# A change to a kernel

A Trainium2 kernel in Tile for eight cores. Each change is traced through the code before it is run; then its result is given, and at the end why.

## The inputs

From the reference program:

~~~python
kernel_name = 'mk_conv_preact_d2_conv_nchw16_0fffe8'
~~~

The reference program's inputs, by name, type and shape, before any split over the cores:

~~~text
x: bfloat16 [32, 16, 256, 256]
L0_conv_weight_int8: bfloat16 [16, 16, 3, 3]
L0_conv_scale_weight: bfloat16 [16]
L0_conv_bias: bfloat16 [16]
L1_conv_w_real: bfloat16 [16, 16, 3, 3]
L1_conv_w_imag: bfloat16 [16, 16, 3, 3]
L1_conv_b_real: bfloat16 [16]
L1_conv_b_imag: bfloat16 [16]
~~~

## The kernel

This version passes the check below. Parts that the changes do not touch are left out, as marked.

~~~python
import numpy as np
import ml_dtypes
from concourse import mybir
from concourse.libnrt import PhysicalAddress, get_dma_mask_from_physical, logical_to_physical_core_id
BF = mybir.dt.bfloat16
F16 = mybir.dt.float16
F32 = mybir.dt.float32
ALU = mybir.AluOpType
ACT = mybir.ActivationFunctionType
AX = mybir.AxisListType
TH = 2 * np.pi / 256
EPS = 1e-5
def input_shard_spec():
    return {"x": (("core_a", "core_b", "hbm"), None, None, None)}
def _constants():
# ... lines 16 to 22 left out
    m = np.arange(256)
    iv = np.zeros((128, 2, 256))
    cv = np.full(128, 2.0)
    cv[0] = 1
    cw = np.full(128, 2.0)
    cw[127] = 1
    iv[:, 0] = cv[:, None] / 256 * np.cos(TH * np.outer(v, m + 0.5))
    iv[:, 1] = -cw[:, None] / 256 * np.sin(TH * np.outer(v + 1, m + 0.5))
    n = np.arange(256).reshape(64, 4)
    eye = np.eye(16)
    cs, sn = np.cos(TH * n), np.sin(TH * n)
    mt = np.zeros((2, 4, 16, 32, 4, 16))
    for n4 in range(4):
        for b in range(32):
            C, S = cs[b, n4], sn[b, n4]
            mt[0, n4, :, b, 0] = eye
            mt[1, n4, :, b, 1] = eye
            mt[0, n4, :, b, 2] = eye * C
            mt[1, n4, :, b, 2] = -eye * S
# ... lines 42 to 56 stand in the diff
            a[0, ri, :, :, ri, n4] = eye[:, None, :]
            a[1, ri, :, :, ri, n4] = cs[:, n4][None, :, None] * eye[:, None, :]
            a[2, ri, :, :, ri, n4] = sn[:, n4][None, :, None] * eye[:, None, :]
    a = a.reshape(96, 64 * 128)
    e = np.zeros((64, 2, 128))
    e[0, 0], e[1, 0] = np.cos(TH * v / 2), np.sin(TH * v / 2)
    e[0, 1], e[1, 1] = -np.sin(TH * (v + 1) / 2), np.cos(TH * (v + 1) / 2)
    e = e.reshape(64, 256)
    bf = lambda z: np.ascontiguousarray(z).astype(ml_dtypes.bfloat16)
    c["fi"] = bf(np.concatenate([fw.reshape(128, 256), iv.reshape(128, 512)], 1))
    c["mt"], c["f"], c["a"], c["e"] = bf(mt), bf(f), bf(a), bf(e)
    ch = p % 16
    grp = ((ch[:, None] // 2) == (ch[None, :] // 2)).astype(np.float64)
    ri = p // 64
    re = (ri == 0).astype(np.float64)
    N = 2 * 65536.0
    misc = np.zeros((128, 128 + 12))
# ... lines 74 to 86 left out
    for dh in range(3):
        for q in range(128):
            mk[q, dh, hi[q] + 2 - dh] = 1
    dm = np.zeros((128, 64))
    dm[p, p % 64] = 1
    bs = np.zeros((128, 6, 16))
# ... lines 93 to 96 left out
def kernel(tc, ins, outs):
    nc = tc.nc
    x, out = ins["x"], outs[0]
    C = _constants()
    dconst = {k: nc.inline_tensor(v, name="cst_" + k) for k, v in C.items()}
    V, A, P, T = nc.vector, nc.scalar, nc.gpsimd, nc.tensor
    def pool(name, bufs=1):
        return ctx.enter_context(tc.sbuf_pool(name=name, bufs=bufs))
    def ppool(name, bufs=1):
        return ctx.enter_context(tc.psum_pool(name=name, bufs=bufs))
    from contextlib import ExitStack
    with ExitStack() as ctx:
        cst = pool("cst")
        big = pool("big", 1)
        qp = pool("q", 1)
        tp = pool("t", 1)
        zp = pool("z", 2)
        zbp = pool("zb", 1)
# ... lines 115 to 123 stand in the diff
            return ops.tile([128, 512], F32, name="o")
        setup = ExitStack()
        su = setup.enter_context(tc.sbuf_pool(name="su", bufs=1))
        xs = []
        for s in range(4):
            xt = big.tile([128, 64 * 132], BF, name="big%d" % s)
            xs.append(xt)
        xv = [t[:, 0:8192].rearrange("p (b w) -> p b w", b=32) for t in xs]
        m32 = cst.tile([128, 140], F32, name="m32")
        m32b = su.tile([128, 256], F32, name="m32b")
# ... lines 134 to 140 stand in the diff
        b0 = cst.tile([16, 1], BF, name="b0")
        wr = su.tile([16, 144], BF, name="wr")
# ... lines 143 to 173 stand in the diff
        msk = [m32[:, 128 + i : 129 + i] for i in range(4)]
        reM, imM = m32[:, 132:133], m32[:, 133:134]
        wgt = m32[:, 134:137]
        sgn = m32[:, 137:138]
        REP = m32b[0:16, 128:256]
        Gb = bfm[:, 0:128]
        IDb = bfm[:, 128:256]
        TM = bfm[:, 256:274].rearrange("p (d r) -> p d r", d=3)
        dmask = bfm[:, 274:338]
# ... lines 183 to 251 stand in the diff
        T.matmul(sp[:, 0:8], G0, ssq[:].rearrange("p s h -> p (s h)"), start=True, stop=True)
        N0 = 2 * 65536.0
        V.tensor_scalar(out=mean, in0=gsum[:], scalar1=1 / N0, scalar2=None, op0=ALU.mult)
        V.tensor_tensor(out=am, in0=mean, in1=mean, op=ALU.mult)
        V.tensor_reduce(out=ex2, in_=sp[:, 0:8].rearrange("p (s h) -> p s h", h=2), axis=AX.X, op=ALU.add)
        V.scalar_tensor_tensor(out=ex2, in0=ex2, scalar=1 / N0, in1=am, op0=ALU.mult, op1=ALU.subtract)
# ... lines 258 to 266 stand in the diff
        V.tensor_tensor(out=t0[:, 0:4], in0=t0[:, 0:4], in1=t0[:, 4:8], op=ALU.max)
        V.tensor_tensor(out=t0[:, 0:4], in0=t0[:, 0:4], in1=rstd, op=ALU.mult)
# ... lines 269 to 274 stand in the diff
            cc.wait_inc(recv, 16, acquire=[every[:]])
        em = cst.tile([128, 1], F32, name="em")
        V.tensor_reduce(out=em[:], in_=every[:].rearrange("p r f -> p (r f)"), axis=AX.X, op=ALU.max)
        ep = xtile()
        T.transpose(ep[0:1, 0:128], em[:], ID)
        g1 = cst.tile([1, 1], F32, name="g1")
        V.tensor_reduce(out=g1[:], in_=ep[0:1, 0:128], axis=AX.X, op=ALU.max)
        on = cst.tile([1, 128], F32, name="on")
        V.memset(on[:], 1.0)
        ep2 = xtile()
        T.matmul(ep2[:, 0:1], on[:], g1[:], start=True, stop=True)
        sc = cst.tile([128, 1], F32, name="sc")
        rsc = cst.tile([128, 1], F32, name="rsc")
        V.tensor_scalar(out=sc[:], in0=ep2[:, 0:1], scalar1=1 / 128.0, scalar2=None, op0=ALU.mult)
        V.reciprocal(out=rsc[:], in_=sc[:])
        qa = cst.tile([128, 4], F32, name="qa")
        qb = cst.tile([128, 4], F32, name="qb")
        V.tensor_scalar(out=qa[:], in0=rstd, scalar1=rsc[:], scalar2=None, op0=ALU.mult)
        V.tensor_tensor(out=qb[:], in0=qa[:], in1=mean, op=ALU.mult)
        V.tensor_scalar(out=qb[:], in0=qb[:], scalar1=-1.0, scalar2=1536.0, op0=ALU.mult, op1=ALU.add)
        rid = cst.tile([128, 64], BF, name="rid")
        for h in range(2):
            q = slice(64 * h, 64 * h + 64)
            V.tensor_scalar(out=rid[q], in0=IDb[q, q], scalar1=rsc[q], scalar2=None, op0=ALU.mult)
        beta = cst.tile([128, 1], F32, name="beta")
        V.tensor_tensor(out=beta[:], in0=b128[:], in1=rsc[:], op=ALU.mult)
        bet2 = cst.tile([128, 3], F32, name="bet2")
        bb = cst.tile([128, 2], F32, name="bb")
        V.tensor_copy(out=bb[:, 0:1], in_=beta[:])
        V.tensor_tensor(out=bb[:, 1:2], in0=beta[:], in1=beta[:], op=ALU.mult)
        bp2 = xtile()
        T.matmul(bp2[:, 0:2], G0, bb[:], start=True, stop=True)
        V.tensor_scalar(out=bet2[:, 0:2], in0=bp2[:, 0:2], scalar1=1 / 16.0, scalar2=None, op0=ALU.mult)
        V.tensor_scalar(out=bet2[:, 2:3], in0=beta[:], scalar1=2.0, scalar2=None, op0=ALU.mult)
# ... lines 309 to 396 stand in the diff
        for qt in qbuf + qedge:
            V.memset(qt[:, :, 0:1], 0)
            V.memset(qt[:, :, 257:258], 0)
        dum = cst.tile([128, 512], BF, name="dum")
        bp = {}
        def quant(dst, src, n, s, name):
            t = tp.tile([128, 4, 256], F16, name="t")[:, 0:n]
            V.tensor_scalar(out=t, in0=src, scalar1=qa[:, s : s + 1], scalar2=qb[:, s : s + 1], op0=ALU.mult, op1=ALU.add)
            V.tensor_scalar(out=t, in0=t, scalar1=1663.0, scalar2=1409.0, op0=ALU.min, op1=ALU.max)
            V.tensor_scalar(out=dst[:, :, 1:257], in0=t, scalar1=1536.0, scalar2=None, op0=ALU.subtract)
        def quant_chunk(s, c):
# ... lines 408 to 424 stand in the diff
            blocks = [(4 * u, 1, 6, 0), (4 * u + 1, 0, 6, 3), (4 * u + 2, 0, 6, 7), (4 * u + 3, 0, 5, 11), (4 * u - 1, 5, 6, 0), (4 * u + 4, 0, 1, 15)]
            for h in range(2):
                for hb, r0, r1, n0 in blocks:
                    if hb < 0 or hb > 31:
                        continue
                    q = qbuf[(hb // 4) % 4]
                    for dw in range(3):
                        for t in range(2):
                            g = slice(64 * t, 64 * t + 64)
                            mm(t, h, n0, n0 + r1 - r0, q[g, hb % 4, 128 * h + dw : 128 * h + dw + 128], tt[g, dw, r0:r1, :].rearrange("p r o -> p (r o)"))
                for b in range(4):
                    for t in range(2):
                        g = slice(64 * t, 64 * t + 64)
                        mm(t, h, 4 * b, 4 * b + 4, xv[s][g, 4 * u + b, 128 * h : 128 * h + 128], rid[g])
            if u in (0, 7):
                e = 0 if u == 0 else 1
                for h in range(2):
                    for dw in range(3):
                        mm(1 - e, h, 15 * e, 15 * e + 1, qedge[s % 2][:, e, 128 * h + dw : 128 * h + dw + 128], tx[:, e, dw])
            zt = zp.tile([128, 2, 2, 256], BF, name="z")
            zb = zbp.tile([128, 2, 256], BF, name="zb")
            A.copy(out=zb[:], in_=cvb[:, :, 1])
            V.tensor_tensor(out=zt[:, 0], in0=cvb[:, :, 0], in1=zb[:], op=ALU.add)
            V.tensor_tensor(out=zt[:, 1], in0=cvb[:, :, 0], in1=zb[:], op=ALU.subtract)
# ... lines 449 to 473 stand in the diff
            c5 = sm.tile([128, 2], F32, name="c5")
# ... lines 475 to 481 stand in the diff
            V.tensor_tensor(out=e2[:, 2:3], in0=e2[:, 1:2], in1=e2[:, 1:2], op=ALU.mult)
            V.tensor_tensor(out=e2[:, 2:3], in0=e2[:, 0:1], in1=e2[:, 2:3], op=ALU.subtract)
            V.tensor_scalar(out=e2[:, 2:3], in0=e2[:, 2:3], scalar1=0.0, scalar2=s2[:], op0=ALU.max, op1=ALU.mult)
            V.tensor_scalar(out=e2[:, 2:3], in0=e2[:, 2:3], scalar1=EPS, scalar2=None, op0=ALU.add)
            A.activation(out=e2[:, 3:4], in_=e2[:, 2:3], func=ACT.Sqrt)
            V.reciprocal(out=e2[:, 4:5], in_=e2[:, 3:4])
            V.tensor_tensor(out=e2[:, 5:6], in0=e2[:, 1:2], in1=beta[:], op=ALU.subtract)
            V.tensor_scalar(out=e2[:, 6:7], in0=e2[:, 5:6], scalar1=e2[:, 4:5], scalar2=256.0, op0=ALU.mult, op1=ALU.mult)
            V.tensor_tensor(out=e2[:, 7:8], in0=e2[:, 6:7], in1=reM, op=ALU.mult)
            S["rstd"] = e2[:, 4:5]
            sb = sm.tile([128, 2], F32, name="sb")
            V.tensor_tensor(out=sb[:, 0:1], in0=e2[:, 1:2], in1=sc[:], op=ALU.mult)
            V.tensor_scalar(out=sb[:, 1:2], in0=e2[:, 5:6], scalar1=256.0, scalar2=reM, op0=ALU.mult, op1=ALU.mult)
            S["bias"] = sb[:, 0:1]
# ... lines 496 to 511 stand in the diff
            V.tensor_copy(out=ct[:, 0], in_=cp[:, 0:129])
            A.activation(out=ct[:, 1], in_=cp[:, 0:129], func=ACT.Identity, scale=sgn)
# ... lines 514 to 531 stand in the diff
            xh = bp["xh"].tile([128, 4, 132], BF, name="xh")
            pos = 8 * (h % 8) + 4 * (h // 8)
            V.tensor_scalar(out=xh[:, :, 0:131], in0=S["X"][:, pos : pos + 4, 0:131], scalar1=S["rstd"], scalar2=None, op0=ALU.mult)
            for ri in range(2):
                q = slice(64 * ri, 64 * ri + 64)
                V.copy_predicated(
                    out=wt[q, 4 * h : 4 * h + 4, 1 + 3 * ri].rearrange("p b n o -> p b (n o)"),
                    mask=dmask8[q].unsqueeze(1).to_broadcast([64, 4, 64]),
                    data=S["dg"][q, 4 * h : 4 * h + 4].unsqueeze(2).to_broadcast([64, 4, 64]),
                )
            return ys, xh
        def mix(s, h, ys, xh):
            S = state[s]
            for b in range(4):
                bb = 4 * h + b
                for w in (-1, 0, 1, 2):
                    l = xh[:, b, 1 + w : 129 + w]
                    if w == -1:
                        o, r = ys[:, 0, :, b], wt[:, bb, 0]
                    elif w == 2:
                        o, r = ys[:, 1, :, b], wt[:, bb, 5]
                    else:
                        o, r = ys[:, :, :, b], wt[:, bb, 1 + 2 * w : 3 + 2 * w]
                    T.matmul(o, l, r, start=False, stop=(b == 3 and w == 2), skip_group_check=True)
            sl = h % 2
            if sl == 0:
                S["Y"] = bp["y"].tile([128, 2, 4, 8, 16], BF, name="y")
            o = S["Y"][:].rearrange("p r n i o -> p (r n) i o")[:, :, 4 * sl : 4 * sl + 4]
            i = ys[:].rearrange("p r n i o -> p (r n) i o")
            if sl == 0:
                V.tensor_copy(out=o, in_=i)
            else:
                A.copy(out=o, in_=i)
        def irfft(s, k, half, Y):
            S = state[s]
            if half == 0:
                S["ost"] = bp["ost"].tile([128, 4, 256], BF, name="ost")
            ost = S["ost"]
            o = otile()
            for r in range(2):
                for ri in range(2):
                    T.matmul(o[:, 256 * r : 256 * r + 256], Y[:, ri, 2 * half + r].rearrange("p i o -> p (i o)"), iv[:, ri], start=(ri == 0), stop=(ri == 1))
            A.activation(out=ost[:, 2 * half : 2 * half + 2], in_=o[:].rearrange("p (r m) -> p r m", r=2), func=ACT.Identity, scale=sc[:], bias=S["bias"])
            if half == 1:
                send(s, k, ost)
        def send(s, k, ost):
            rec = bp["rec"].tile([128, 7, 1024], BF, name="rec")
            def dst(rank):
                return out[4 * rank + s].rearrange("o (k i r) w -> k i o (r w)", k=8, i=8)[k]
            with tc.collective(replica_groups=[list(range(8))], shared_outs=[rec[:]], sems=1, stream="r%d" % ((8 * s + k) % 3), alternate_barrier_sems=True) as cc:
                (sem,) = cc.sems
                for arm in tc.SwitchCoreId([mybir.EngineType.Pool, mybir.EngineType.SP]):
# ... lines 584 to 587 left out
                    if r == 0:
                        cc.wait_entry_barrier(synchronizes=[])
                        cc.wait_inc(sem, 56, acquire=[rec[:]])
                        for q in range(7):
                            nc.sync.dma_start(out=dst(q + 1), in_=rec[:, q])
                        nc.sync.dma_start(out=dst(0), in_=ost[:].rearrange("p r w -> p (r w)"))
# ... lines 594 to 599 left out
                    else:
                        oth = [0, 1, 2, 3, 8, 9, 10, 11]
                        j = ((arm.pa.phys % 4) - (tgt % 4)) % 4
                        use = oth
# ... lines 604 to 638 stand in the diff
~~~

## The check

Each version is built for the chip and then run in the instruction-level simulator with its race detector on. The run must end, and the outputs must be finite and agree with the reference within bounds. A version can fail by a data race, a semaphore race, a deadlock, NaN or inf, wrong values, a read of memory that it has not written, or a refusal by the build. The simulator fills memory that was never written with NaN and refuses most reads of bytes that still belong to an earlier tile. Tile gives a tile its slot at its first write; tiles of one tag take their slots in the order in which the code first writes them, while other ready work may be reordered; a deadlock over slots is found when the kernel is built.

## Change 1, to the kernel above

~~~diff
--- before.py
+++ after.py
@@ -42,15 +42,19 @@
             mt[0, n4, :, b, 3] = eye * S
             mt[1, n4, :, b, 3] = eye * C
     mt = mt.reshape(128, 32 * 64) / 256
-    f = np.zeros((2, 4, 16, 2, 64, 16))
-    for g in range(2):
-        a = np.arange(64) + 64 * g
-        C = np.cos(TH * a)[None, :, None] * eye[:, None, :]
-        S = np.sin(TH * a)[None, :, None] * eye[:, None, :]
-        O = np.ones(64)[None, :, None] * eye[:, None, :]
-        f[g, 0, :, 0], f[g, 1, :, 0], f[g, 2, :, 0] = -C, -S, -O
-        f[g, 0, :, 1], f[g, 1, :, 1], f[g, 3, :, 1] = S, -C, -O
-    f = f.reshape(128, 2 * 64 * 16)
+    f = np.zeros((2, 4, 16, 128, 16))
+    a = np.arange(128)
+    C = np.cos(TH * a)[None, :, None] * eye[:, None, :]
+    S = np.sin(TH * a)[None, :, None] * eye[:, None, :]
+    O = np.ones(128)[None, :, None] * eye[:, None, :]
+    f[0, 0], f[0, 1], f[0, 2] = -C, -S, -O
+    f[1, 0], f[1, 1], f[1, 3] = S, -C, -O
+    f = f.reshape(128, 128 * 16)
+    z = np.zeros((16, 3, 256))
+    z[np.arange(16), :, 128 + np.arange(16)] = 1
+    z[np.arange(16), 1, 192 + np.arange(16)] = 1
+    z[np.arange(16), 2, 192 + np.arange(16)] = -1
+    c["z"] = z.reshape(16, 768).astype(ml_dtypes.bfloat16)
     a = np.zeros((3, 2, 16, 64, 2, 4, 16))
     for ri in range(2):
         for n4 in range(4):
@@ -115,9 +119,10 @@
         sm = pool("sm", 2)
         cvp = ppool("cv", 1)
         xps = ppool("xps", 2)
-        yps = ppool("yps", 2)
         ops = ppool("ops", 2)
-        cvb = cvp.tile([128, 2, 2, 256], F32, name="cvb")
+        early = ExitStack()
+        cve = early.enter_context(tc.psum_pool(name="cve", bufs=1))
+        cvbs = [cvp.tile([128, 2, 2, 256], F32, name="cvb"), cve.tile([128, 2, 2, 256], F32, name="cvb2")]
         def xtile():
             return xps.tile([128, 512], F32, name="xp")
         def otile():
@@ -134,7 +139,7 @@
         bfm = cst.tile([128, 434], BF, name="bfm")
         fi = cst.tile([128, 768], BF, name="fi")
         mt = cst.tile([128, 32, 64], BF, name="mt")
-        ft = cst.tile([128, 2, 64, 16], BF, name="ft")
+        ft = cst.tile([128, 128, 16], BF, name="ft")
         et = cst.tile([64, 2, 128], BF, name="et")
         w0 = su.tile([16, 144], BF, name="w0")
         sw = cst.tile([16, 1], BF, name="sw")
@@ -143,31 +148,34 @@
         wi = su.tile([16, 144], BF, name="wi")
         bri = cst.tile([64, 16], BF, name="bri")
         at = su.tile([96, 64, 128], BF, name="at")
-        V.memset(bri[:], 0)
+        zc = su.tile([16, 3, 256], BF, name="zc")
         D = nc.sync
+        def load(s, parts):
+            src = x[s].rearrange("c (t b i) w -> t i c b w", t=2, i=4)
+            w = 32 // parts
+            for h in range(parts):
+                for i in range(8):
+                    (D, A)[i % 2 if s == 0 else 0].dma_start(out=xv[s][16 * i : 16 * i + 16, w * h : w * h + w], in_=src[i // 4, i % 4][:, w * h : w * h + w])
+        load(0, 2)
+        P.dma_start(out=wr[:], in_=ins["L1_conv_w_real"].rearrange("o c h w -> o (c h w)"))
+        P.dma_start(out=wi[:], in_=ins["L1_conv_w_imag"].rearrange("o c h w -> o (c h w)"))
+        P.dma_start(out=w0[:], in_=ins["L0_conv_weight_int8"].rearrange("o c h w -> o (c h w)"))
+        P.dma_start(out=sw[:], in_=ins["L0_conv_scale_weight"].rearrange("(o u) -> o u", u=1))
+        P.dma_start(out=b0[:], in_=ins["L0_conv_bias"].rearrange("(o u) -> o u", u=1))
+        P.memset(bri[:], 0)
+        P.dma_start(out=bri[0:1, :], in_=ins["L1_conv_b_real"].rearrange("(u o) -> u o", u=1))
+        P.dma_start(out=bri[1:2, :], in_=ins["L1_conv_b_imag"].rearrange("(u o) -> u o", u=1))
         D.dma_start(out=bfm[:], in_=dconst["bfm"][:, :])
-        for s in range(4):
-            src = x[s].rearrange("c (t b i) w -> t i c b w", t=2, i=4)
-            nh = 2 if s in (0, 3) else 1
-            for h in range(nh):
-                w = 32 // nh
-                for i in range(8):
-                    (P if s == 0 and h == 1 else D).dma_start(out=xv[s][16 * i : 16 * i + 16, w * h : w * h + w], in_=src[i // 4, i % 4][:, w * h : w * h + w])
-            if s == 0:
-                D.dma_start(out=w0[:], in_=ins["L0_conv_weight_int8"].rearrange("o c h w -> o (c h w)"))
-                D.dma_start(out=sw[:], in_=ins["L0_conv_scale_weight"].rearrange("(o u) -> o u", u=1))
-                D.dma_start(out=b0[:], in_=ins["L0_conv_bias"].rearrange("(o u) -> o u", u=1))
-                D.dma_start(out=m32[:], in_=dconst["m32"][:, :])
-                D.dma_start(out=m32b[:], in_=dconst["m32b"][:, :])
-        D.dma_start(out=wr[:], in_=ins["L1_conv_w_real"].rearrange("o c h w -> o (c h w)"))
-        D.dma_start(out=wi[:], in_=ins["L1_conv_w_imag"].rearrange("o c h w -> o (c h w)"))
-        D.dma_start(out=bri[0:1, :], in_=ins["L1_conv_b_real"].rearrange("(u o) -> u o", u=1))
-        D.dma_start(out=bri[1:2, :], in_=ins["L1_conv_b_imag"].rearrange("(u o) -> u o", u=1))
+        D.dma_start(out=zc[:].rearrange("c k w -> c (k w)"), in_=dconst["z"][:, :])
+        load(1, 2)
+        load(2, 1)
+        D.dma_start(out=m32[:], in_=dconst["m32"][:, :])
+        D.dma_start(out=m32b[:], in_=dconst["m32b"][:, :])
+        load(3, 1)
+        D.dma_start(out=at[:].rearrange("p b k -> p (b k)"), in_=dconst["a"][:, :])
         D.dma_start(out=fi[:], in_=dconst["fi"][:, :])
-        for j in range(4):
-            D.dma_start(out=at[:, 16 * j : 16 * j + 16].rearrange("p b k -> p (b k)"), in_=dconst["a"][:, 2048 * j : 2048 * j + 2048])
         D.dma_start(out=mt[:].rearrange("p b k -> p (b k)"), in_=dconst["mt"][:, :])
-        D.dma_start(out=ft[:].rearrange("p r n o -> p (r n o)"), in_=dconst["f"][:, :])
+        D.dma_start(out=ft[:].rearrange("p n o -> p (n o)"), in_=dconst["f"][:, :])
         D.dma_start(out=et[:].rearrange("p r v -> p (r v)"), in_=dconst["e"][:, :])
         G0 = m32[:, 0:128]
         ID = m32b[:, 0:128]
@@ -183,69 +191,111 @@
         bsel = bfm[0:96, 338:434]
         fw = fi[:, 0:256].rearrange("p (r q v) -> p r q v", r=2, q=2)
         iv = fi[:, 256:768].rearrange("p (r v) -> p r v", r=2)
-        wrep = su.tile([16, 9, 8, 16], BF, name="wrep")
-        for i in range(8):
-            V.tensor_copy(out=wrep[:, :, i, :], in_=w0[:].rearrange("o (c k) -> o k c", k=9))
-        swf = cst.tile([16, 1], F32, name="swf")
-        b0f = cst.tile([16, 1], F32, name="b0f")
-        V.tensor_copy(out=swf[:], in_=sw[:])
-        V.tensor_copy(out=b0f[:], in_=b0[:])
-        dsw = cst.tile([16, 16], BF, name="dsw")
-        V.tensor_scalar(out=dsw[:], in0=IDb[0:16, 0:16], scalar1=swf[:], scalar2=None, op0=ALU.mult)
-        vps = xtile()
-        for k in range(9):
-            T.matmul(vps[:, 16 * k : 16 * k + 16], wrep[:, k].rearrange("o i c -> o (i c)"), dsw[:], start=(k == 0), stop=True, skip_group_check=True)
-        vw = su.tile([128, 3, 3, 16], BF, name="vw")
-        V.tensor_copy(out=vw[:].rearrange("p a b o -> p (a b o)"), in_=vps[:, 0:144])
-        tt = cst.tile([128, 3, 6, 16], BF, name="tt")
-        ttmp = su.tile([128, 3, 6, 16], BF, name="ttmp")
-        for dh in range(3):
-            dst = tt if dh == 0 else ttmp
-            for dw in range(3):
-                V.tensor_tensor(
-                    out=dst[:, dw],
-                    in0=vw[:, dh, dw].unsqueeze(1).to_broadcast([128, 6, 16]),
-                    in1=TM[:, dh].unsqueeze(2).to_broadcast([128, 6, 16]),
-                    op=ALU.mult,
-                )
-            if dh:
-                V.tensor_tensor(out=tt[:], in0=tt[:], in1=ttmp[:], op=ALU.add)
-        tx = cst.tile([128, 2, 3, 16], BF, name="tx")
-        V.memset(tx[:].rearrange("p a d o -> p (a d o)"), 0)
-        V.tensor_copy(out=tx[0:64, 0], in_=tt[0:64, :, 5, :])
-        V.tensor_copy(out=tx[64:128, 1], in_=tt[64:128, :, 0, :])
-        bps = xtile()
-        T.matmul(bps[:, 0:1], REP, b0f[:], start=True, stop=True)
-        b128 = cst.tile([128, 1], F32, name="b128")
-        V.tensor_copy(out=b128[:], in_=bps[:, 0:1])
+        wf = [su.tile([16, 16, 3, 3], F32, name="wf%d" % i) for i in range(2)]
+        P.tensor_copy(out=wf[0][:].rearrange("c o h w -> c (o h w)"), in_=wr[:])
+        P.tensor_copy(out=wf[1][:].rearrange("c o h w -> c (o h w)"), in_=wi[:])
+        ev = su.tile([16, 3, 2, 3, 16], F32, name="ev")
+        tmp = su.tile([16, 3, 16], F32, name="evt")
+        tm2 = su.tile([16, 3, 16], F32, name="evt2")
+        ch, sh = float(np.cos(TH / 2)), float(np.sin(TH / 2))
+        for dv in (-1, 0, 1):
+            R = wf[0][:, :, :, 1 - dv].rearrange("c o h -> c h o")
+            I = wf[1][:, :, :, 1 - dv].rearrange("c o h -> c h o")
+            j = dv + 1
+            if dv == 0:
+                P.tensor_copy(out=ev[:, j, 0], in_=R)
+                P.tensor_copy(out=ev[:, j, 1], in_=I)
+            else:
+                P.tensor_scalar(out=tmp[:], in0=I, scalar1=-sh * dv, scalar2=None, op0=ALU.mult)
+                P.tensor_scalar(out=tm2[:], in0=R, scalar1=ch, scalar2=None, op0=ALU.mult)
+                P.tensor_tensor(out=ev[:, j, 0], in0=tm2[:], in1=tmp[:], op=ALU.add)
+                P.tensor_scalar(out=tmp[:], in0=R, scalar1=sh * dv, scalar2=None, op0=ALU.mult)
+                P.tensor_scalar(out=tm2[:], in0=I, scalar1=ch, scalar2=None, op0=ALU.mult)
+                P.tensor_tensor(out=ev[:, j, 1], in0=tm2[:], in1=tmp[:], op=ALU.add)
+        bs = su.tile([16, 3, 3, 2, 16], F32, name="bs")
+        for j in range(3):
+            P.tensor_copy(out=bs[:, 0, j], in_=ev[:, j, :, 1])
+            P.tensor_tensor(out=bs[:, 1, j], in0=ev[:, j, :, 0], in1=ev[:, j, :, 2], op=ALU.add)
+            P.tensor_tensor(out=bs[:, 2, j, 0], in0=ev[:, j, 1, 0], in1=ev[:, j, 1, 2], op=ALU.subtract)
+            P.tensor_tensor(out=bs[:, 2, j, 1], in0=ev[:, j, 0, 2], in1=ev[:, j, 0, 0], op=ALU.subtract)
+        bm = su.tile([16, 2, 3, 6, 16], BF, name="bm")
+        G_RE = {-1: 0, 0: 1, 1: 3}
+        G_IM = {-1: 2, 0: 4, 1: 5}
+        for dv in (-1, 0, 1):
+            R, I = bs[:, :, dv + 1, 0], bs[:, :, dv + 1, 1]
+            P.tensor_copy(out=bm[:, 0, :, G_RE[dv]], in_=R)
+            P.tensor_copy(out=bm[:, 0, :, G_IM[dv]], in_=I)
+            P.tensor_scalar(out=bm[:, 1, :, G_RE[dv]], in0=I, scalar1=-1.0, scalar2=None, op0=ALU.mult)
+            P.tensor_copy(out=bm[:, 1, :, G_IM[dv]], in_=R)
+        dsrc = su.tile([16, 2, 2, 3, 2, 16], BF, name="dsrc")
+        for pt, h in ((0, 0), (1, 2)):
+            R, I = ev[:, :, 0, h], ev[:, :, 1, h]
+            P.tensor_copy(out=dsrc[:, pt, 0, :, 0], in_=R)
+            P.tensor_copy(out=dsrc[:, pt, 0, :, 1], in_=I)
+            P.tensor_scalar(out=dsrc[:, pt, 1, :, 0], in0=I, scalar1=-1.0, scalar2=None, op0=ALU.mult)
+            P.tensor_copy(out=dsrc[:, pt, 1, :, 1], in_=R)
+        one = cst.tile([128, 1], F32, name="one")
+        V.memset(one[:], 1.0)
+        A.activation(out=one[:], in_=one[:], func=ACT.Sqrt)
         ssq = cst.tile([128, 4, 2], F32, name="ssq")
-        mx = cst.tile([128, 4, 2], F32, name="mx")
-        mn = cst.tile([128, 4, 2], F32, name="mn")
+        mm2 = cst.tile([128, 2, 4], F32, name="mm2")
         gsum = cst.tile([128, 4], F32, name="gsum")
-        scr = su.tile([128, 4096], BF, name="scr")
-        scr2 = su.tile([128, 4096], BF, name="scr2")
-        V.memset(mn[:].rearrange("p s k -> p (s k)"), 3.0e38)
-        V.memset(mx[:].rearrange("p s k -> p (s k)"), -3.0e38)
-        def tree(eng, buf, src, n, o, dst):
-            w = n // 2
-            eng.tensor_tensor(out=buf[:, 0:w], in0=src[:, 0:w], in1=src[:, w : 2 * w], op=o)
-            while w > 256:
-                w //= 2
-                eng.tensor_tensor(out=buf[:, 0:w], in0=buf[:, 0:w], in1=buf[:, w : 2 * w], op=o)
-            V.tensor_reduce(out=dst, in_=buf[:, 0:w], axis=AX.X, op=o)
-        for s in range(4):
+        wt = cst.tile([128, 64, 6, 4, 16], BF, name="wt")
+        wflat = wt[:].rearrange("p b j n o -> p (b j n o)")
+        scr = wflat[:, 0:8192].rearrange("p (k w) -> p k w", k=2)
+        scr2 = wflat[:, 8192:12288]
+        tb = wflat[:, 12288:16384].rearrange("p (k s w) -> p k s w", k=2, s=4)
+        MM = (ALU.max, ALU.min)
+        def stats(s):
             xf = xs[s][:, 0:8192]
             cs0 = otile()
             for j in range(16):
                 T.matmul(cs0[:], Gb, xf[:, 512 * j : 512 * j + 512], start=(j == 0), stop=(j == 15))
             for h in range(2):
-                A.activation(out=scr2[:], in_=xf[:, 4096 * h : 4096 * h + 4096], func=ACT.Square, accum_out=ssq[:, s, h : h + 1])
-            nh = 2 if s in (0, 3) else 1
-            for h in range(nh):
-                w = 8192 // nh
-                tree(V, scr, xf[:, w * h : w * h + w], w, ALU.max, mx[:, s, h : h + 1])
-                tree(V, scr, xf[:, w * h : w * h + w], w, ALU.min, mn[:, s, h : h + 1])
-            V.tensor_reduce(out=gsum[:, s : s + 1], in_=cs0[:], axis=AX.X, op=ALU.add)
+                A.activation(out=scr2, in_=xf[:, 4096 * h : 4096 * h + 4096], func=ACT.Square, accum_out=ssq[:, s, h : h + 1])
+            A.activation(out=scr2[:, 0:512], in_=cs0[:], func=ACT.Identity, accum_out=gsum[:, s : s + 1])
+            parts = (2, 2, 1, 1)[s]
+            w = 4096 // parts
+            for h in range(parts):
+                for k in range(2):
+                    V.tensor_tensor(out=scr[:, k, w * h : w * h + w], in0=xf[:, 2 * w * h : 2 * w * h + w], in1=xf[:, 2 * w * h + w : 2 * w * h + 2 * w], op=MM[k])
+            for w in (2048, 1024, 512):
+                for k in range(2):
+                    o = tb[:, k, s] if w == 512 else scr[:, k, 0:w]
+                    V.tensor_tensor(out=o, in0=scr[:, k, 0:w], in1=scr[:, k, w : 2 * w], op=MM[k])
+        for s in range(3):
+            stats(s)
+        bmv = cst.tile([96, 96], BF, name="bmv")
+        wp = xtile()
+        for b in range(3):
+            for ri in range(2):
+                q = 128 - 16 * (2 * b + ri)
+                T.matmul(wp[0:96, 0:96], zc[:, 0, q : q + 96], bm[:, ri, b].rearrange("c j o -> c (j o)"), start=(b + ri == 0), stop=(b + ri == 3))
+        A.copy(out=bmv[:], in_=wp[0:96, 0:96])
+        dj = cst.tile([128, 3, 2, 4, 16], BF, name="dj")
+        wp = xtile()
+        wq = wp[:, 0:384].rearrange("p (j d q o) -> p j d q o", j=3, d=2, q=4)
+        first = True
+        for d in range(2):
+            for pt in range(2):
+                for ri in range(2):
+                    q = 128 - 16 * (2 * pt + ri)
+                    T.matmul(wq[:, :, d, 2 * pt : 2 * pt + 2], zc[:, 1 + pt, q : q + 128], dsrc[:, pt, ri], start=first, stop=True, skip_group_check=True)
+                    first = False
+        A.copy(out=dj[:].rearrange("p j d q o -> p (j d q o)"), in_=wp[:, 0:384])
+        md = cst.tile([128, 64], F32, name="md")
+        bd = cst.tile([96, 1], BF, name="bd")
+        bdt = su.tile([96, 96], F32, name="bdt")
+        bdf = su.tile([96, 1], F32, name="bdf")
+        P.tensor_tensor(out=bdt[:], in0=bmv[:], in1=bsel, op=ALU.mult)
+        A.activation(out=bdt[:], in_=bdt[:], func=ACT.Identity, accum_out=bdf[:])
+        A.copy(out=bd[:], in_=bdf[:])
+        stats(3)
+        for w in (256, 128, 64, 32):
+            for k in range(2):
+                V.tensor_tensor(out=tb[:, k, :, 0:w], in0=tb[:, k, :, 0:w], in1=tb[:, k, :, w : 2 * w], op=MM[k])
+        for k in range(2):
+            V.tensor_reduce(out=mm2[:, k], in_=tb[:, k, :, 0:32], axis=AX.X, op=MM[k])
         st = cst.tile([128, 16], F32, name="st0")
         mean, ex2, rstd, am = st[:, 0:4], st[:, 4:8], st[:, 8:12], st[:, 12:16]
         sp = xtile()
@@ -258,9 +308,6 @@
         V.tensor_scalar(out=ex2, in0=ex2, scalar1=0.0, scalar2=EPS, op0=ALU.max, op1=ALU.add)
         A.activation(out=rstd, in_=ex2, func=ACT.Sqrt)
         V.reciprocal(out=rstd, in_=rstd)
-        mm2 = cst.tile([128, 2, 4], F32, name="mm2")
-        V.tensor_reduce(out=mm2[:, 0], in_=mx[:], axis=AX.X, op=ALU.max)
-        V.tensor_reduce(out=mm2[:, 1], in_=mn[:], axis=AX.X, op=ALU.min)
         t0 = cst.tile([128, 8], F32, name="t0")
         V.tensor_tensor(out=t0[:, 0:4], in0=mm2[:, 0], in1=mean, op=ALU.subtract)
         V.tensor_tensor(out=t0[:, 4:8], in0=mean, in1=mm2[:, 1], op=ALU.subtract)
@@ -269,6 +316,56 @@
         mine = cst.tile([128, 1], F32, name="mine")
         every = cst.tile([128, 8, 1], F32, name="every")
         V.tensor_reduce(out=mine[:], in_=t0[:, 0:4], axis=AX.X, op=ALU.max)
+        wrep = su.tile([16, 9, 8, 16], BF, name="wrep")
+        P.tensor_copy(out=wrep[:], in_=w0[:].rearrange("o (c k) -> o k c", k=9).unsqueeze(2).to_broadcast([16, 9, 8, 16]))
+        swf = cst.tile([16, 1], F32, name="swf")
+        b0f = cst.tile([16, 1], F32, name="b0f")
+        P.tensor_copy(out=swf[:], in_=sw[:])
+        P.tensor_copy(out=b0f[:], in_=b0[:])
+        dsw = cst.tile([16, 16], BF, name="dsw")
+        P.tensor_scalar(out=dsw[:], in0=IDb[0:16, 0:16], scalar1=swf[:], scalar2=None, op0=ALU.mult)
+        vps = xtile()
+        for k in range(9):
+            T.matmul(vps[:, 16 * k : 16 * k + 16], wrep[:, k].rearrange("o i c -> o (i c)"), dsw[:], start=(k == 0), stop=True, skip_group_check=True)
+        vw = su.tile([128, 3, 3, 16], BF, name="vw")
+        A.copy(out=vw[:].rearrange("p a b o -> p (a b o)"), in_=vps[:, 0:144])
+        tt = cst.tile([128, 3, 6, 16], BF, name="tt")
+        ttmp = su.tile([128, 3, 6, 16], BF, name="ttmp")
+        for dh in range(3):
+            dst = tt if dh == 0 else ttmp
+            for dw in range(3):
+                P.tensor_tensor(
+                    out=dst[:, dw],
+                    in0=vw[:, dh, dw].unsqueeze(1).to_broadcast([128, 6, 16]),
+                    in1=TM[:, dh].unsqueeze(2).to_broadcast([128, 6, 16]),
+                    op=ALU.mult,
+                )
+            if dh:
+                P.tensor_tensor(out=tt[:], in0=tt[:], in1=ttmp[:], op=ALU.add)
+        tx = cst.tile([128, 2, 3, 16], BF, name="tx")
+        P.memset(tx[:].rearrange("p a d o -> p (a d o)"), 0)
+        P.tensor_copy(out=tx[0:64, 0], in_=tt[0:64, :, 5, :])
+        P.tensor_copy(out=tx[64:128, 1], in_=tt[64:128, :, 0, :])
+        bps = xtile()
+        T.matmul(bps[:, 0:1], REP, b0f[:], start=True, stop=True)
+        b128 = cst.tile([128, 1], F32, name="b128")
+        A.copy(out=b128[:], in_=bps[:, 0:1])
+        we = su.tile([128, 64, 96], BF, name="we")
+        for q5 in range(13):
+            b0_, b1_ = 5 * q5, min(64, 5 * q5 + 5)
+            wp = otile()
+            for b in range(b0_, b1_):
+                T.matmul(wp[:, 96 * (b - b0_) : 96 * (b - b0_) + 96], at[:, b], bmv[:], start=(b == b0_), stop=True, skip_group_check=True)
+            A.copy(out=we[:, b0_:b1_].rearrange("p b k -> p (b k)"), in_=wp[:, 0 : 96 * (b1_ - b0_)])
+        wp = otile()
+        for b in range(64):
+            T.matmul(wp[:, b : b + 1], at[:, b], bd[:], start=(b == 0), stop=True, skip_group_check=True)
+        A.copy(out=md[:], in_=wp[:, 0:64])
+        wv = wt[:].rearrange("p b j n o -> p (b j) n o")
+        wev = we[:].rearrange("p b (j o) -> p (b j) o", o=16)
+        for h in range(4):
+            for i in range(4):
+                V.tensor_scalar(out=wv[:, 96 * h : 96 * h + 96, i], in0=wev[:, 96 * h : 96 * h + 96], scalar1=msk[i], scalar2=None, op0=ALU.mult)
         with tc.collective(replica_groups=[list(range(8))], shared_outs=[every[:]], sems=1, alternate_barrier_sems=True) as cc:
             (recv,) = cc.sems
             inc = cc.remote_dma_broadcast_einops(every[:], mine[:], remote_sem=recv, repeat="R p f -> S p R f")
@@ -309,88 +406,6 @@
         s2 = cst.tile([128, 1], F32, name="s2")
         V.tensor_tensor(out=s2[:], in0=sc[:], in1=sc[:], op=ALU.mult)
         V.tensor_scalar(out=bri[:], in0=bri[:], scalar1=rsc[0:64], scalar2=None, op0=ALU.mult)
-        wf = [su.tile([16, 16, 3, 3], F32, name="wf%d" % i) for i in range(2)]
-        V.tensor_copy(out=wf[0][:].rearrange("c o h w -> c (o h w)"), in_=wr[:])
-        V.tensor_copy(out=wf[1][:].rearrange("c o h w -> c (o h w)"), in_=wi[:])
-        ev = su.tile([16, 3, 2, 3, 16], F32, name="ev")
-        tmp = su.tile([16, 3, 16], F32, name="evt")
-        ch, sh = float(np.cos(TH / 2)), float(np.sin(TH / 2))
-        for dv in (-1, 0, 1):
-            R = wf[0][:, :, :, 1 - dv].rearrange("c o h -> c h o")
-            I = wf[1][:, :, :, 1 - dv].rearrange("c o h -> c h o")
-            j = dv + 1
-            if dv == 0:
-                V.tensor_copy(out=ev[:, j, 0], in_=R)
-                V.tensor_copy(out=ev[:, j, 1], in_=I)
-            else:
-                V.tensor_scalar(out=tmp[:], in0=I, scalar1=-sh * dv, scalar2=None, op0=ALU.mult)
-                V.scalar_tensor_tensor(out=ev[:, j, 0], in0=R, scalar=ch, in1=tmp[:], op0=ALU.mult, op1=ALU.add)
-                V.tensor_scalar(out=tmp[:], in0=R, scalar1=sh * dv, scalar2=None, op0=ALU.mult)
-                V.scalar_tensor_tensor(out=ev[:, j, 1], in0=I, scalar=ch, in1=tmp[:], op0=ALU.mult, op1=ALU.add)
-        bs = su.tile([16, 3, 3, 2, 16], F32, name="bs")
-        for j in range(3):
-            V.tensor_copy(out=bs[:, 0, j], in_=ev[:, j, :, 1])
-            V.tensor_tensor(out=bs[:, 1, j], in0=ev[:, j, :, 0], in1=ev[:, j, :, 2], op=ALU.add)
-            V.tensor_tensor(out=bs[:, 2, j, 0], in0=ev[:, j, 1, 0], in1=ev[:, j, 1, 2], op=ALU.subtract)
-            V.tensor_tensor(out=bs[:, 2, j, 1], in0=ev[:, j, 0, 2], in1=ev[:, j, 0, 0], op=ALU.subtract)
-        bm = su.tile([16, 2, 3, 6, 16], BF, name="bm")
-        G_RE = {-1: 0, 0: 1, 1: 3}
-        G_IM = {-1: 2, 0: 4, 1: 5}
-        for dv in (-1, 0, 1):
-            R, I = bs[:, :, dv + 1, 0], bs[:, :, dv + 1, 1]
-            V.tensor_copy(out=bm[:, 0, :, G_RE[dv]], in_=R)
-            V.tensor_copy(out=bm[:, 0, :, G_IM[dv]], in_=I)
-            V.tensor_scalar(out=bm[:, 1, :, G_RE[dv]], in0=I, scalar1=-1.0, scalar2=None, op0=ALU.mult)
-            V.tensor_copy(out=bm[:, 1, :, G_IM[dv]], in_=R)
-        bmv = cst.tile([96, 96], BF, name="bmv")
-        for b in range(3):
-            for ri in range(2):
-                q = 16 * (2 * b + ri)
-                nc.sync.dma_start(out=bmv[q : q + 16, :], in_=bm[:, ri, b].rearrange("c j o -> c (j o)"))
-        dsrc = su.tile([16, 2, 2, 3, 2, 16], BF, name="dsrc")
-        dneg = su.tile([16, 2, 3, 2, 16], BF, name="dneg")
-        for pt, h in ((0, 0), (1, 2)):
-            for dv in (-1, 0, 1):
-                R, I = ev[:, dv + 1, 0, h], ev[:, dv + 1, 1, h]
-                V.tensor_copy(out=dsrc[:, pt, 0, dv + 1, 0], in_=R)
-                V.tensor_copy(out=dsrc[:, pt, 0, dv + 1, 1], in_=I)
-                V.tensor_scalar(out=dsrc[:, pt, 1, dv + 1, 0], in0=I, scalar1=-1.0, scalar2=None, op0=ALU.mult)
-                V.tensor_copy(out=dsrc[:, pt, 1, dv + 1, 1], in_=R)
-        V.tensor_scalar(out=dneg[:].rearrange("c a b r o -> c (a b r o)"), in0=dsrc[:, 1].rearrange("c a b r o -> c (a b r o)"), scalar1=-1.0, scalar2=None, op0=ALU.mult)
-        dj = cst.tile([128, 3, 2, 4, 16], BF, name="dj")
-        V.memset(dj[:].rearrange("p j d q o -> p (j d q o)"), 0)
-        for pt in range(2):
-            for ri in range(2):
-                q = 16 * (2 * pt + ri)
-                for d, par in ((0, 0), (0, 1), (1, 0), (1, 1)):
-                    src = dneg[:, ri] if (pt == 1 and par == 1) else dsrc[:, pt, ri]
-                    nc.sync.dma_start(out=dj[64 * par + q : 64 * par + q + 16, :, d, 2 * pt : 2 * pt + 2, :], in_=src)
-        wt = cst.tile([128, 64, 6, 4, 16], BF, name="wt")
-        md = cst.tile([128, 64], F32, name="md")
-        bd = cst.tile([96, 1], BF, name="bd")
-        bdt = su.tile([96, 96], F32, name="bdt")
-        bdf = su.tile([96, 1], F32, name="bdf")
-        V.tensor_tensor(out=bdt[:], in0=bmv[:], in1=bsel, op=ALU.mult)
-        V.tensor_reduce(out=bdf[:], in_=bdt[:], axis=AX.X, op=ALU.add)
-        V.tensor_copy(out=bd[:], in_=bdf[:])
-        def expand(q5):
-            b0_, b1_ = 5 * q5, min(64, 5 * q5 + 5)
-            nb = b1_ - b0_
-            wp = otile()
-            for b in range(nb):
-                T.matmul(wp[:, 96 * b : 96 * b + 96], at[:, b0_ + b], bmv[:], start=(b == 0), stop=True, skip_group_check=True)
-            pv = wp[:, 0 : 96 * nb].rearrange("p (q o) -> p q o", o=16)
-            wv = wt[:, b0_:b1_].rearrange("p b j n o -> p (b j) n o")
-            for i in range(4):
-                if i % 2:
-                    V.tensor_scalar(out=wv[:, :, i], in0=pv, scalar1=msk[i], scalar2=None, op0=ALU.mult)
-                else:
-                    A.activation(out=wv[:, :, i], in_=pv, func=ACT.Identity, scale=msk[i])
-        def expand_diag():
-            wp = otile()
-            for b in range(64):
-                T.matmul(wp[:, b : b + 1], at[:, b], bd[:], start=(b == 0), stop=True, skip_group_check=True)
-            V.tensor_copy(out=md[:], in_=wp[:, 0:64])
         state = {}
         qbuf = [qp.tile([128, 4, 258], BF, name="q%d" % i) for i in range(4)]
         qedge = [qp.tile([128, 2, 258], BF, name="qe%d" % i) for i in range(2)]
@@ -408,17 +423,20 @@
             quant(qbuf[c % 4], xv[s][:, 4 * c : 4 * c + 4], 4, s, "t")
         def start(s):
             S = state[s] = {}
-            quant(qedge[s % 2], xv[s][:, 31::-31], 2, s, "te")
             quant_chunk(s, 0)
             S["X"] = xs[s][:].rearrange("p (b v) -> p b v", b=64)
             S["acc"] = sm.tile([128, 16], F32, name="acc")
+            S["c1"] = sm.tile([128, 64], F32, name="c1")
         def conv(s, u):
             if u == 0:
                 start(s)
             S = state[s]
             if u < 7:
                 quant_chunk(s, u + 1)
+            if u == 0:
+                quant(qedge[s % 2], xv[s][:, 31::-31], 2, s, "te")
             first = [True, True]
+            cvb = cvbs[(8 * s + u) % 2 if 8 * s + u < 9 else 0]
             def mm(t, h, n0, n1, l, r):
                 T.matmul(cvb[:, t, h, 16 * n0 : 16 * n1], l, r, start=first[t], stop=False, skip_group_check=True)
                 first[t] = False
@@ -449,25 +467,33 @@
             S["z"] = zt
         def dft(s, u, zt):
             S = state[s]
+            xp2 = []
             for t in range(2):
                 xp = xtile()
+                xp2.append(xp)
                 for b in range(4):
                     for q in range(2):
                         for ri in range(2):
                             T.matmul(xp[64 * ri : 64 * ri + 64, 128 * b + q : 128 * b + 128 : 2], zt[:, q, t, 64 * b : 64 * b + 64], fw[:, ri, q], start=(b == 0 and q == 0), stop=True, skip_group_check=True)
+            for t in range(2):
                 o = S["X"][:, 8 * u + 4 * t : 8 * u + 4 * t + 4, 1:129]
-                A.copy(out=o, in_=xp[:].rearrange("p (b v) -> p b v", b=4))
+                A.copy(out=o, in_=xp2[t][:].rearrange("p (b v) -> p b v", b=4))
+            for t in range(2):
+                o = S["X"][:, 8 * u + 4 * t : 8 * u + 4 * t + 4, 1:129]
                 A.activation(out=dum[:].rearrange("p (b v) -> p b v", b=4), in_=o, func=ACT.Square, accum_out=S["acc"][:, 2 * u + t : 2 * u + t + 1])
+            X, c1 = S["X"][:, 8 * u : 8 * u + 8], S["c1"][:, 8 * u : 8 * u + 8]
+            for t in range(2):
+                V.tensor_copy(out=c1[:, 4 * t : 4 * t + 4], in_=xp2[t][:, 0:512:128])
+            V.tensor_scalar(out=X[:, :, 129], in0=c1, scalar1=imM, scalar2=None, op0=ALU.mult)
+            V.tensor_scalar(out=X[:, :, 1], in0=c1, scalar1=reM, scalar2=None, op0=ALU.mult)
         def stageA_end(s):
             S = state[s]
             X = S["X"]
             c4 = sm.tile([128, 4], F32, name="c4")
             V.tensor_reduce(out=c4[:, 0:1], in_=S["acc"][:], axis=AX.X, op=ALU.add)
             dm = sm.tile([128, 64], F32, name="dm")
-            A.activation(out=dm[:], in_=X[:, :, 1], func=ACT.Square, accum_out=c4[:, 1:2])
-            V.tensor_reduce(out=c4[:, 2:3], in_=X[:, :, 1], axis=AX.X, op=ALU.add)
-            V.tensor_scalar(out=X[:, :, 129], in0=X[:, :, 1], scalar1=imM, scalar2=None, op0=ALU.mult)
-            V.tensor_scalar(out=X[:, :, 1], in0=X[:, :, 1], scalar1=reM, scalar2=None, op0=ALU.mult)
+            A.activation(out=dm[:], in_=S["c1"][:], func=ACT.Square, accum_out=c4[:, 1:2])
+            V.tensor_reduce(out=c4[:, 2:3], in_=S["c1"][:], axis=AX.X, op=ALU.add)
             V.memset(X[:, :, 0:1], 0)
             V.memset(X[:, :, 130:131], 0)
             V.tensor_tensor(out=c4[:, 0:3], in0=c4[:, 0:3], in1=wgt, op=ALU.mult)
@@ -475,7 +501,15 @@
             V.tensor_tensor(out=c5[:, 0:1], in0=c4[:, 2:3], in1=bet2[:, 2:3], op=ALU.mult)
             V.tensor_tensor(out=c5[:, 1:2], in0=c4[:, 0:1], in1=c4[:, 1:2], op=ALU.add)
             V.tensor_tensor(out=c4[:, 1:2], in0=c5[:, 0:1], in1=c5[:, 1:2], op=ALU.add)
-            sp = xtile()
+            mp = S["mp"] = xtile()
+            for b in range(32):
+                for hf in range(2):
+                    T.matmul(mp[64 * hf : 64 * hf + 64, 0:129], mt[:, b], X[:, 8 * (b // 4) + 4 * hf + b % 4, 1:130], start=(b == 0), stop=(b == 31), skip_group_check=True)
+            S["c4"] = c4
+        def stageA_stats(s):
+            S = state[s]
+            X, mp, c4 = S["X"], S["mp"], S["c4"]
+            sp = otile()
             T.matmul(sp[:, 0:2], G0, c4[:, 1:3], start=True, stop=True)
             e2 = sm.tile([128, 8], F32, name="e2")
             V.tensor_tensor(out=e2[:, 0:2], in0=sp[:, 0:2], in1=bet2[:, 1::-1], op=ALU.add)
@@ -496,16 +530,16 @@
             dg = sm.tile([128, 64], BF, name="dg")
             V.tensor_scalar(out=dg[:], in0=md[:], scalar1=e2[:, 3:4], scalar2=None, op0=ALU.add)
             S["dg"] = dg
-            mp = xtile()
-            for b in range(32):
-                for hf in range(2):
-                    T.matmul(mp[64 * hf : 64 * hf + 64, 0:129], mt[:, b], X[:, 8 * (b // 4) + 4 * hf + b % 4, 1:130], start=(b == 0), stop=(b == 31), skip_group_check=True)
             V.tensor_scalar(out=X[:, :, 1], in0=X[:, :, 1], scalar1=sb[:, 1:2], scalar2=None, op0=ALU.subtract)
             stb = sm.tile([128, 132], BF, name="stb")
             V.memset(stb[:], 0)
             A.activation(out=stb[:, 1:130], in_=mp[:, 0:129], func=ACT.Identity, scale=e2[:, 4:5])
             V.tensor_scalar(out=stb[0:16, 1:2], in0=mp[0:16, 0:1], scalar1=e2[0:16, 4:5], scalar2=e2[0:16, 6:7], op0=ALU.mult, op1=ALU.subtract)
-            cp = xtile()
+            S["stb"] = stb
+        def stageA_corr(s):
+            S = state[s]
+            stb = S["stb"]
+            cp = otile()
             for j in range(3):
                 T.matmul(cp[:, 0:129], dj[:, j].rearrange("p d q o -> p (d q o)"), stb[:, j : j + 129], start=(j == 0), stop=(j == 2))
             ct = sm.tile([128, 2, 129], BF, name="ct")
@@ -514,18 +548,19 @@
             S["ct"] = ct
         def open_b():
             setup.close()
+            early.close()
+            bp["yps"] = ppool("yps", 2)
             bp["xh"] = pool("xh", 2)
             bp["y"] = pool("y", 2)
             bp["ost"] = pool("ost", 3)
             bp["rec"] = pool("rec", 3)
         def corr(s, h):
             S = state[s]
-            ys = S["ys"] = yps.tile([128, 2, 4, 4, 16], F32, name="ys")
-            g = (h // 4) % 2
-            pr = slice(64 * g, 64 * g + 64)
-            r0 = 16 * (h % 4)
+            ys = S["ys"] = bp["yps"].tile([128, 2, 4, 4, 16], F32, name="ys")
+            r0 = 16 * (h % 8)
             for ri in range(2):
-                T.matmul(ys[:, ri].rearrange("p n b o -> p b n o"), S["ct"][pr, h // 8, ri : ri + 128], ft[pr, ri, r0 : r0 + 16].rearrange("p (b n) o -> p b n o", n=4), start=(ri == 0), stop=False, skip_group_check=True)
+                pr = slice(64 * ri, 64 * ri + 64)
+                T.matmul(ys[:, ri].rearrange("p n b o -> p b n o"), S["ct"][pr, h // 8, ri : ri + 128], ft[pr, r0 : r0 + 16].rearrange("p (b n) o -> p b n o", n=4), start=(ri == 0), stop=False, skip_group_check=True)
             if h == 0:
                 for ri in range(2):
                     T.matmul(ys[:, ri, 0, 0], et[:, ri], bri[:], start=False, stop=False, skip_group_check=True)
@@ -604,35 +639,31 @@
                     cc.remote_dma(rec[:, r - 1, :], ost[:].rearrange("p r w -> p (r w)"), remote_sem=sem, pid=pa.pnc, routing_id=pa.rid, dma_engine_mask=sum(1 << b for b in use))
         dmask8 = cst.tile([128, 64], mybir.dt.uint16, name="dmask8")
         V.tensor_copy(out=dmask8[:], in_=dmask)
-        LAG = 9
+        LAG = 10
         zprev = None
         Yof = {}
         with tc.manual_schedule(engines={mybir.EngineType.PE}):
             for g in range(32 + LAG + 2):
                 m = g - LAG
-                B = 0 <= m < 32
-                if B:
-                    yx = [corr(m // 8, 2 * (m % 8) + h) for h in range(2)]
+                c = m - 1
                 if g < 32:
                     conv(g // 8, g % 8)
+                if g == 9:
+                    open_b()
+                if g > 8 and g % 8 == 1 and g < 34:
+                    stageA_stats(g // 8 - 1)
+                if g > 8 and g % 8 == 2 and g < 35:
+                    stageA_corr(g // 8 - 1)
+                if 0 <= c < 32:
+                    for h in range(2):
+                        irfft(c // 8, c % 8, h, Yof[c])
                 if 1 <= g <= 32:
                     dft((g - 1) // 8, (g - 1) % 8, zprev)
                     if g % 8 == 0:
                         stageA_end(g // 8 - 1)
                 if g < 32:
                     zprev = state[g // 8]["z"]
-                if g < 7:
-                    expand(2 * g)
-                    if 2 * g + 1 < 13:
-                        expand(2 * g + 1)
-                if g == 7:
-                    expand_diag()
-                    open_b()
-                c = m - 1
-                for h in range(2):
-                    if 0 <= c < 32:
-                        irfft(c // 8, c % 8, h, Yof[c])
-                    if B:
-                        mix(m // 8, 2 * (m % 8) + h, *yx[h])
-                if B:
+                if 0 <= m < 32:
+                    for h in range(2):
+                        mix(m // 8, 2 * (m % 8) + h, *corr(m // 8, 2 * (m % 8) + h))
                     Yof[m] = state[m // 8]["Y"]
~~~

### Trace

**Step 1. Inventory, in diff order.**
- `_constants`: `f` becomes (2,4,16,128,16); a new constant `z` is [16, 768].
- PSUM pools: `yps` leaves the start; `cve` with `cvb2` (2 banks) joins it.
- Loads: `ft` is [128,128,16], `zc` is new; x loads go through SP and ACT, small weights through Pool.
- Statistics: `scr`, `scr2` and `tb` become views of `wt`; `mm2` is built from `tb`; `gsum` comes from an ACT accumulator.
- Weight preparation moves to Pool; `bmv` and `dj` come from matmuls against `zc` instead of DMAs.
- `we` is new; `wt` is filled by VectorE from `we` before the collective.
- `start`/`conv`: later `qedge`, two conv accumulators.
- `dft`: two live `xp` tiles, new `c1`.
- `stageA_end` is split into three; `mp` is held across an iteration.
- `open_b` closes `early` and opens `yps`.
- `corr`: partition half chosen by `ri`.
- Main loop: LAG 10, new order.

**Step 2. PSUM space.** `cvb` is 1024 fp32, 2 banks; `cvb2` 2; `xps` 2; `ops` 2: 8 banks. After `early.close()`, `yps` takes 2 banks (`ys` is 2·4·4·16 = 512 fp32, one bank each). The total stays 8.
Is `cvb2` used after closing? The index is `(8 * s + u) % 2 if 8 * s + u < 9 else 0`: g=7 picks 1, g=8 picks 0, g=9 onward 0. `open_b` comes at g=9, so no.

**Step 3. Scratch inside `wt`.** It has 64·6·4·16 = 24576 elements; the views end at 16384. For s=0, w=2048: h=0 combines xf[0:2048] with [2048:4096], and h=1 combines [4096:6144] with [6144:8192]. For s=3, w=4096 covers all. Folds 2048, 1024, 512 land in `tb[:, k, s]`; folds 256 to 32 and the reduce follow. The final fill runs h=0..3 over 96 rows each and i=0..3, so all 384·4 blocks are written. Those writes follow the reads in program order on tracked tiles. Nothing stale remains.

**Step 4. `bmv` by matmul.** Row m of the selector is one where q+m = 128+c, with q = 128−16(2b+ri), so m = 16(2b+ri)+c: the removed DMA's destination. The smallest q is 48, the largest slice is 128:224. Start falls on b=ri=0, stop on b=2, ri=1. It matches.

**Step 5. `dj` by matmul.** For pt=1, ri=1, q=80: the slice 80:208 gives +1 at rows 48+c and −1 at rows 112+c, which is the old `dneg` half. One start clears the bank's bits; later matmuls overwrite fresh columns and add where written. All 3·2·4·16 = 384 columns are reached. Both `d` halves are equal.

**Step 6. Pool operands.** Does any `P.` operation read PSUM? `vps` and `bps` leave through `A.copy`; `wf`, `ev`, `bs`, `bm`, `dsrc`, `wrep`, `tt` are SBUF. The `wrep` source is [16,9,8,16], partition plus three dimensions. None touches PSUM.

**Step 7. In-place X.** X rows 8u..8u+7 occupy 1056u to 1056u+1055, reaching at most 256 elements into x chunk u+1. `dft(u)` runs after `conv(u+1)`, which has read chunk u+1 and quantised u+2. The new writes at columns 129 and 1 stay in the same rows and follow the Square reads. `qedge` reads rows 31 and 0 in the u=0 iteration, before any `dft` of that sample.

**Step 8. Slots and order.** At g=8 `dft(0,7)` uses two `xp` slots, then `mp` takes one. At g=9 `stageA_stats(0)` issues its `sp` matmul before `dft(1,0)`; `stb` frees `mp`, so the second `xp` can proceed. At g=10 `stageA_corr(0)` precedes `corr(0,0)`. At g=34 s=3 is corrected and m=24 begins. `dg(0)` is needed until g=17, `dg(1)` is written at g=17, `dg(2)` at g=25: two buffers suffice. `irfft` at c=31 runs at g=42, inside range(44). No cycle appears.

**Step 9. `corr` values.** Old rows were g·64+q·16+c with angle index 64g+16(h%4); new `r0 = 16 * (h % 8)` gives the same index. The partition half now selects the sine/cosine set, and `ct` halves are duplicates through `d`. The numbers agree.

**Step 10. `corr` on the array.** The new lines are `pr = slice(64 * ri, 64 * ri + 64)` and `T.matmul(ys[:, ri]..., S["ct"][pr, ...], ft[pr, ...], ...)`. With h=0: ri=0 contracts partitions 0–63, writing columns 0–255 of `ys`; ri=1 contracts partitions 64–127, writing columns 256–511. `ys` is one 2 KiB bank, and both outputs cover all 128 partitions. These are two different row tiles writing one bank in every quadrant, back to back on PE, with no wait between.

Does issue order close this? The Trainium skill's PSUM page says different row tiles may not access one bank at the same time, that software must separate them, and that such writes raise a collision or give wrong sums. Its TensorE page says row-tiled matmuls overlap, starting about 4 ns apart. Queue order is therefore insufficient, and Tile's dependency tracking adds only queue order between two TensorE instructions.

The old code used one `pr` for both `ri`, so they shared a row tile. `conv` uses halves by `t`, but `cvb[:, t]` puts each t in its own bank. At h=0 the `et` matmuls (rows 0–63) also follow the ri=1 matmul into that bank. No printed line separates them. This repeats for all 16 h of each sample.

**Step 11. Weighing.** Space, indices, slots and values close. The unclosed place is step 10, first met at g=10: unordered TensorE writes from two row tiles into one bank. Whether the detector flags concurrent row tiles with disjoint columns is the main uncertainty. The forecast is a PSUM bank conflict in `corr`.

Verdict before the run: it fails with a data race (chance of passing: 42 in 100).

### Result

The version failed with a data race.

~~~text
concourse.bass_interp.WorkerRaceCondition: Worker process crashed during simulation: 1 (exit code 1), 2 (exit code 1), 3 (exit code 1), 4 (exit code 1), 5 (exit code 1), 6 (exit code 1), 7 (exit code 1), 8 (exit code 1)
Worker 1 raised bass_rust.PsumBankConflict: PSUM bank conflict (core 0): PE WRITE(ys_2337) and the earlier PE WRITE(ys_2337) both use PSUM bank 6, partitions 0-31, and nothing orders them: the earlier instruction is PE instruction #3112 and engine PE is only synchronized with PE instructions through #3046. PSUM collision: two Tensor Engine matmuls from different row tiles (stationary operands at SBUF partitions 0 and 64, tiling mode 64x128) write the same PSUM bank quadrant (partitions 0-127 and 0-127) without ordering. The PE array runs different row tiles of one tiling mode concurrently; on  [cut]
Prior Instruction I-2338 :  PE Matmult wait:S[DMAHW7_88]>=112 out=[dt.float32@ys_2337_set:[[512, 128], [16, 4], [64, 4], [1, 16]]] in=[dt.bfloat16@ft_141_set:[[2048, 64], [1, 256]], dt.bfloat16@ct_2292_set:[[258, 64], [1, 128]]] start_tensor_calc=True stop_tensor_calc=False tile_size=(64, 128) tile_position=(0, 0) ldweights=False  layer=timed_kernel
Current Instruction I-2339 :  PE Matmult out=[dt.float32@ys_2337_set+256:[[512, 128], [16, 4], [64, 4], [1, 16]]] in=[dt.bfloat16@ft_141_set+131072:[[2048, 64], [1, 256]], dt.bfloat16@ct_2292_set+16513:[[258, 64], [1, 128]]] start_tensor_calc=False stop_tensor_calc=False tile_size=(64, 128) tile_position=(64, 0) ldweights=False  layer=timed_kernel
Prior Instruction Traceback:
File "kernel.py", line 668, in kernel
mix(m // 8, 2 * (m % 8) + h, *corr(m // 8, 2 * (m % 8) + h))
File "kernel.py", line 563, in corr
T.matmul(ys[:, ri].rearrange("p n b o -> p b n o"), S["ct"][pr, h // 8, ri : ri + 128], ft[pr, r0 : r0 + 16].rearrange("p (b n) o -> p b n 
~~~

## Trying a fix

Step 10 found this: I-2338 at tile_position (0, 0) and I-2339 at (64, 0) both write ys_2337 in bank 6, set off by `pr = slice(64 * ri, 64 * ri + 64)`. Both `ri` need one row tile; regrouping `f` by angle half supplies it without another bank.

~~~diff
--- before.py
+++ after.py
@@ -50,5 +50,5 @@
     f[0, 0], f[0, 1], f[0, 2] = -C, -S, -O
     f[1, 0], f[1, 1], f[1, 3] = S, -C, -O
-    f = f.reshape(128, 128 * 16)
+    f = f.reshape(2, 4, 16, 2, 64, 16).transpose(3, 1, 2, 0, 4, 5).reshape(128, 128 * 16)
     z = np.zeros((16, 3, 256))
     z[np.arange(16), :, 128 + np.arange(16)] = 1
@@ -558,7 +558,8 @@
             S = state[s]
             ys = S["ys"] = bp["yps"].tile([128, 2, 4, 4, 16], F32, name="ys")
-            r0 = 16 * (h % 8)
+            g = (h // 4) % 2
+            pr = slice(64 * g, 64 * g + 64)
             for ri in range(2):
-                pr = slice(64 * ri, 64 * ri + 64)
+                r0 = 64 * ri + 16 * (h % 4)
                 T.matmul(ys[:, ri].rearrange("p n b o -> p b n o"), S["ct"][pr, h // 8, ri : ri + 128], ft[pr, r0 : r0 + 16].rearrange("p (b n) o -> p b n o", n=4), start=(ri == 0), stop=False, skip_group_check=True)
             if h == 0:
~~~

Each `ys` bank now gets both correction matmuls from one row tile, and at h=0 the `et` matmuls share partitions 0-63. The angle index is 64g+16(h%4), equal to 16(h%8), and `ct` is duplicated across halves, so values hold. `ft` keeps its size, so SBUF and PSUM totals stay. The remaining risk is a later fault in the mixing, output or collective part that this stop hid; the trace found none. Chance of passing: 84 in 100.

The patched version passed the check.

The run confirms that the detector accepts `corr` with both `ri` matmuls on one row tile; the patched version was not run on a chip. The patch cures the fault and adds no wait. It gives up only the split of the two `ri` over different partition halves. The cause's "Both `ri` need one row tile" is too strong: separate banks or an ordering between the writes would also do.

## Why change 1 failed

The rule is in the Trainium skill's PSUM page: different row tiles of one tiling mode may not write one bank × quadrant unordered, and disjoint columns do not help. Before the change, `g = (h // 4) % 2` chose one `pr` for both values of `ri`, so the `corr` matmuls into each `ys` tile came from one row tile.

A chip would be expected to fail as well (not run): the page reports error 1004 at four or more fp32 columns per matmul, and here there are 256.

The trace in hindsight. The forecast before the run was right, and step 10 decided it, first reached at g=10 when m=0. The result settles step 11's doubt: the detector does flag row tiles that write disjoint columns. The further clash in step 10, `et` after the `ri=1` matmul at h=0, was likely a second instance; the message does not name that pair. The patched version lacks it, since at h=0 `g` is 0 and both the `corr` and the `et` matmuls contract partitions 0–63. Step 10 rested on no left-out line.

To carry over. When a change makes matmuls contract different partition ranges, list which row tile writes each PSUM bank and quadrant. Two different row tiles of one tiling mode writing one bank × quadrant need ordering beyond PE queue order, even on disjoint columns.
